# Autocorrelation cross-attention in the frequency domain plus top-two mixture of experts

A Trainium2 kernel in raw Bass, and a series of changes to it. Each change is traced through the code, then its result is given.

The kernel normalises `x`, takes `x` and the context to the frequency domain with table matmuls, correlates queries with keys, keeps the four best shifts per head and adds the gated attention output to `x`. It then normalises again, routes each token to two of eight experts and sums the expert outputs through `acc` into `o_sb`. Each engine runs its own queue, and only counting semaphores order one queue against another. The 27 full chunks and the split first four and last ones go through `hidden`, `gelu`, `lead_of_hidden`, `rest_of_hidden` and `project`, with two `hid` buffers, three `hidh`/`hidl` slots and counts given by `unit(n, half)`. Expert weights pass through the three-slot ring `we_sb` and are split into `weh` and `wel`, while the eight PSUM banks are handed from one stage to the next.

## The inputs

The reference program's inputs, by name, type and shape:

~~~text
x: float32 [16, 56, 128]
ctx_1024: float32 [16, 1500, 128]
g_xattn: float32 [1]
g_ffn: float32 [1]
L0_xattn_Wq: float32 [128, 128]
L0_xattn_bq: float32 [128]
L0_xattn_Wk: float32 [128, 128]
L0_xattn_bk: float32 [128]
L0_xattn_Wv: float32 [128, 128]
L0_xattn_bv: float32 [128]
L0_xattn_Wo: float32 [128, 128]
L0_xattn_bo: float32 [128]
L0_ffn_W1: float32 [8, 128, 512]
L0_ffn_b1: float32 [8, 512]
L0_ffn_W2: float32 [8, 512, 128]
L0_ffn_b2: float32 [8, 128]
L0_ffn_Wr: float32 [128, 8]
L0_ffn_br: float32 [8]
~~~

## The kernel

This version passes the check below.

~~~python
from contextlib import ExitStack
import numpy as np
import concourse.bass as bass
from concourse import mybir
F32 = mybir.dt.float32
F32R = mybir.dt.float32r
BF16 = mybir.dt.bfloat16
ALU = mybir.AluOpType
ACT = mybir.ActivationFunctionType
AX = mybir.AxisListType
B, L, D = 16, 56, 128
NH = 16
DK = D // NH
TOP = 4
LF = L + 8 - TOP
FILL, TAKEN = 3.0e38, -3.0e38
E, H = 8, 512
ROUTES = 3
HC = H // D
RING = 3
FILL = 13
SLOTS = 3
NT = B // 2
PT = 2 * L
NF = L // 2 + 1
SP = 2 * NF
PS = 2 * SP
HT = NT // 2
HS = HT * PS
TOK = HT * PT
EPS = 1e-5
A_FWD = 0
TAB_A = A_FWD + PS
B_SUM = 0
B_INV = B_SUM + NH
B_MASK = B_INV + L
B_FWD1 = B_MASK + 2 * NH
B_IOTA = B_FWD1 + SP
B_OUT = B_IOTA + L
B_ID = B_OUT + PT
B_REP = B_ID + D
B_OWN = B_REP + D
TAB_B = B_OWN + NT
P_B2, P_B1, P_WR = 0, E, E + E * HC
PCOLS = P_WR + E
def tables():
    pos, freq, part = np.arange(L), np.arange(NF), np.arange(D)
    angle = 2 * np.pi * ((pos[:, None] * freq[None, :]) % L) / L
    cos, sin = np.cos(angle), np.sin(angle)
    fwd = np.concatenate([cos, sin], 1)
    both = np.where((freq == 0) | (freq == L // 2), 1.0, 2.0)[:, None]
    a, b = np.zeros((PT, TAB_A)), np.zeros((D, TAB_B))
    a[:L, A_FWD:A_FWD + SP] = fwd
    a[L:PT, A_FWD + SP:A_FWD + PS] = fwd
    b[:, B_SUM:B_SUM + NH] = part[:, None] // DK == np.arange(NH)
    back = np.concatenate([both * cos.T, both * sin.T]) / L
    for n in range(2):
        rows = slice(n * SP, (n + 1) * SP)
        b[rows, B_INV:B_INV + L] = back / DK
        b[rows, B_MASK + n * NH:B_MASK + (n + 1) * NH] = 1.0
        b[rows, B_OUT + n * L:B_OUT + (n + 1) * L] = back
    b[:L, B_FWD1:B_FWD1 + SP] = fwd
    b[:, B_IOTA:B_IOTA + L] = pos
    b[:, B_ID:B_ID + D] = np.eye(D)
    b[:, B_REP:B_REP + D] = part[:, None] % NH == part[None, :] // DK
    b[:, B_OWN:B_OWN + NT] = part[:, None] // NH == np.arange(NT)
    return a.astype(np.float32), b.astype(np.float32)
def build(nc, x, tab_ctx, w_attn, bias_rows, gates, shared_rows, cols, w_experts, tab_b, out, route_dram):
    with ExitStack() as stack:
        def sb(name, shape, dt=F32):
            return stack.enter_context(nc.sbuf_tensor(name, shape, dt))
        def sem(name):
            return stack.enter_context(nc.semaphore(name))
        ta_c = sb("ta_c", [PT, TAB_A + NT * D])
        ta = ta_c[:, 0:TAB_A]
        c_sb = ta_c[:, TAB_A:TAB_A + NT * D].rearrange("p (i d) -> p i d", d=D)
        tb = sb("tb", [D, TAB_B])
        x_sb = sb("x_sb", [PT, NT, D])
        wa_sb = sb("wa_sb", [D, 4, D])
        rows_sb = sb("rows_sb", [1, 3, D])
        shared = sb("shared", [PT, D + E])
        g_sb = sb("g_sb", [D, 2])
        col_sb = sb("col_sb", [D, PCOLS])
        we_sb = sb("we_sb", [D, RING, 2, H])
        filler = sb("filler", [D, 512], BF16)
        dc = sb("dc", [1, NT])
        tanh_g = sb("tanh_g", [D, 2])
        xres = sb("xres", [PT, NT, D])
        minus_half = sb("minus_half", [PT, HT])
        stat = sb("stat", [PT, NT, 6])
        mv = sb("mv", [PT, NT, 2])
        var = sb("var", [PT, NT])
        rstd = sb("rstd", [PT, NT])
        shift = sb("shift", [PT, NT])
        xn = sb("xn", [PT, NT, D])
        cf = sb("cf", [D, 2, HS])
        xf = sb("xf", [D, 2, HS])
        kf = sb("kf", [D, 2, 2, HS])
        vf = sb("vf", [D, 2, 2, HS])
        prod = sb("prod", [D, 2, 2, HS])
        qk = sb("qk", [D, 2, HS])
        rsb = sb("rsb", [PS, NT, 2 * NH])
        corr_sb = sb("corr_sb", [D, 2, LF])
        top8 = sb("top8", [D, 2, 8])
        ntop = sb("ntop", [D, 2])
        cexp = sb("cexp", [D, 2, L])
        taken = sb("taken", [D, 2, LF])
        wraw = sb("wraw", [D, 2, L])
        wsum = sb("wsum", [D, 2])
        winv = sb("winv", [D, 2])
        wtau_t = sb("wtau_t", [L, 2, D])
        wown = sb("wown", [D, 2, NT, SP])
        tw = sb("tw", [D, 2, 2, HS])
        of = sb("of", [D, 2, HS])
        y_sb = sb("y_sb", [PS, NT, D])
        x2 = sb("x2", [PT, NT, D])
        logit = sb("logit", [PT, NT, E])
        ltop = sb("ltop", [PT, NT, 8])
        ldif = sb("ldif", [PT, NT, E])
        lmask = sb("lmask", [PT, NT, E])
        ltanh = sb("ltanh", [PT, NT, E])
        lnum = sb("lnum", [PT, NT, E])
        lden = sb("lden", [PT, NT, E])
        lrec = sb("lrec", [PT, NT, E])
        lexp = sb("lexp", [PT, NT, E])
        lsum = sb("lsum", [PT, NT])
        linv = sb("linv", [PT, NT])
        route = sb("route", [PT, NT, E])
        route_t = sb("route_t", [E, 2, TOK])
        route_b = sb("route_b", [D, ROUTES, 2, TOK])
        centre = sb("centre", [D, D])
        wrc = sb("wrc", [D, E])
        xth = sb("xth", [D, 2, TOK], F32R)
        xtl = sb("xtl", [D, 2, TOK], F32R)
        weh = sb("weh", [D, E, 2, H], F32R)
        wel = sb("wel", [D, E, 2, H], F32R)
        hid = prod[:, :, :, :].rearrange("p k a s -> p (k a s)")[:, 0:4 * TOK].rearrange("p (s a t) -> p s a t", s=2, a=2)
        hidh = sb("hidh", [D, SLOTS, 2, TOK], F32R)
        hidl = sb("hidl", [D, SLOTS, 2, TOK], F32R)
        scaled = kf[:, :, 0, 0:TOK]
        acc = cf[:, :, 0:TOK]
        x2t = xf[:, :, 0:TOK]
        o_sb = vf[:, :, 1, 0:TOK]
        bank = stack.enter_context(nc.psum_tensor("bank", [D, 8, 512], F32))
        ident = tb[:, B_ID:B_ID + D]
        in_tb, in_wa = sem("in_tb"), sem("in_wa")
        in_c = [sem(f"in_c{half}") for half in range(2)]
        in_x = [sem(f"in_x{half}") for half in range(2)]
        in_rows, in_g, in_shared, in_cols = sem("in_rows"), sem("in_g"), sem("in_shared"), sem("in_cols")
        in_we = [sem(f"in_we{e}") for e in range(E)]
        dve, pool = sem("dve_done"), sem("pool_done")
        warm_ok, dc_ok, half_ok = sem("filler_cleared"), sem("length_in_row"), sem("exponent_ready")
        stat_ok, var_ok, rstd_ok, norm_ok = sem("statistics"), sem("variances"), sem("deviations_inverted"), sem("norm_factors")
        xn_v, xn_s = sem("xn_by_vector"), sem("xn_by_scalar")
        c_spec, cf_ok = sem("context_spectra"), sem("context_spectra_in_sbuf")
        x_spec, xf_ok = sem("x_spectra"), sem("x_spectra_in_sbuf")
        k_proj, v_proj, q_proj = sem("k_projected"), sem("v_projected"), sem("q_projected")
        k_ok, v_ok = sem("k_in_sbuf"), sem("v_in_sbuf")
        qk_mul, qk_ok, heads, rsb_ok = sem("queries_times_keys"), sem("cross_spectra"), sem("head_sums"), sem("head_sums_in_sbuf")
        corr, ntop_ok, cexp_ok = sem("correlations"), sem("top_found"), sem("correlation_exponentials")
        wraw_ok, wt_mm, wt_ok = sem("shift_weights"), sem("shift_weights_transposed"), sem("shift_weights_t_in_sbuf")
        ws_mm, wown_ok, wrep = sem("weight_spectra"), sem("weight_spectra_in_their_columns"), sem("weight_spectra_repeated")
        of_mul, of_ok = sem("weights_times_values"), sem("output_spectra")
        y_mm, y_ok, attn, x2_ok = sem("y_products"), sem("y_in_sbuf"), sem("attention_out"), sem("x2_ready")
        tanh_ok, xres_ok = sem("gates_ready"), sem("residual_with_bias")
        xt_mm, xth_ok, xt_ok = sem("x2_transposed"), sem("x2_lead"), sem("x2_split")
        centre_ok, wrc_mm, wrc_ok = sem("centring_matrix_ready"), sem("router_centred"), sem("router_centred_in_sbuf")
        logit_mm, ldif_ok, ltanh_ok = sem("logits"), sem("logit_differences"), sem("logit_tanh")
        route_ok, route_mm, route_sb, route_out = sem("routes"), sem("routes_transposed"), sem("routes_in_sbuf"), sem("routes_in_dram")
        in_route = [sem(f"route_weights_{e}") for e in range(E)]
        lead_s, lead_p, we_split = sem("weights_lead_by_scalar"), sem("weights_lead_by_pool"), sem("weights_split")
        h_mm, gelu_ok, hid_hi, hid_ok = sem("hidden_products"), sem("gelu_done"), sem("hidden_lead"), sem("hidden_split")
        x2t_mm, x2t_ok, x2_in = sem("x2_turned"), sem("x2_turned_in_sbuf"), sem("x2_in_the_sum")
        y_expert, scaled_ok, acc_ok = sem("expert_products"), sem("expert_taken"), sem("experts_summed")
        sum_ok, stored = sem("sum_complete"), sem("stored")
        BY_VECTOR = (2, 3)
        LEAD_BY_SCALAR, EARLY = 2, 3
        PIECE = 128
        LAST = E * HC - 1
        def spectra(t):
            return t.rearrange("p (b s f) -> p b s f", s=2, f=NF)
        def tiled(t):
            return t.rearrange("p (i d) -> p i d", d=D)
        def normalised(i, times):
            half, j = i // HT, i % HT
            if j < BY_VECTOR[times]:
                return xn_v, times * 2 * BY_VECTOR[0] + half * BY_VECTOR[times] + j + 1
            by_scalar = [HT - n for n in BY_VECTOR]
            return xn_s, times * 2 * by_scalar[0] + half * by_scalar[times] + j - BY_VECTOR[times] + 1
        def unit(n, half):
            if n < HC:
                return n + 1 + HC * half
            return n + HC + 1 + (half if n == LAST else 0)
        SPLITS = [2 * (H // PIECE if e < EARLY else 1) for e in range(E)]
        def split(experts):
            return sum(SPLITS[:experts])
        BOTH = slice(0, 2)
        HALF = (slice(0, 1), slice(1, 2))
        def add_products(engine, products, out_, done):
            p = products.rearrange("p k (b s f) -> p b k s f", s=2, f=NF)
            engine.tensor_tensor(spectra(out_), p[:, :, :, 0, :], p[:, :, :, 1, :], ALU.add).then_inc(done, 1)
        block = stack.enter_context(nc.Block())
        @block.sync
        def _(sp):
            mid = TAB_A + HT * D
            sp.dma_start(x_sb[:, 0:HT, :], x[:, 0:HT, :]).then_inc(in_x[0], 16)
            sp.dma_start(ta_c[:, 0:mid], tab_ctx[:, 0:mid]).then_inc(in_c[0], 16)
            sp.dma_start(wa_sb[:, :, :], w_attn).then_inc(in_wa, 16)
            sp.dma_start(tb[:, :], tab_b).then_inc(in_tb, 16)
            def load_expert(e):
                if e >= RING:
                    sp.wait_ge(we_split, split(e - RING + 1))
                sp.dma_start(we_sb[:, e % RING, :, :], w_experts[e]).then_inc(in_we[e], 16)
            for e in range(RING + EARLY):
                load_expert(e)
            sp.wait_ge(route_sb, 2)
            sp.dma_start(route_dram, route_t[:, :, :]).then_inc(route_out, 16)
            sp.wait_ge(route_out, 16)
            for e in range(E):
                if e >= ROUTES:
                    sp.wait_ge(scaled_ok, 2 * (e - ROUTES + 1))
                sp.dma_start(route_b[:, e % ROUTES, :, :], route_dram[e:e + 1].broadcast_to([D, 2, TOK])).then_inc(in_route[e], 16)
                if e >= 1 and e + RING + EARLY - 1 < E:
                    load_expert(e + RING + EARLY - 1)
            for half in range(2):
                sp.wait_ge(sum_ok, half + 1)
                sp.dma_start(out[:, half, :], o_sb[:, half, :]).then_inc(stored, 16)
            sp.wait_ge(stored, 32)
        @block.gpsimd
        def _(gp):
            gp.dma_start(rows_sb[:, :, :], bias_rows).then_inc(in_rows, 16)
            gp.memset(minus_half[:, :], -0.5).then_inc(half_ok, 1)
            gp.wait_ge(half_ok, 1)
            def invert(times, half):
                tiles = slice(half * HT, (half + 1) * HT)
                gp.wait_ge(var_ok, 2 * times + half + 1)
                gp.tensor_tensor(rstd[:, tiles], var[:, tiles], minus_half[:, :], ALU.pow).then_inc(rstd_ok, 1)
            def rest(e, k):
                for at in range(0, H, PIECE):
                    gp.tensor_tensor(wel[:, e, k, at:at + PIECE], we_sb[:, e % RING, k, at:at + PIECE],
                                     weh[:, e, k, at:at + PIECE].bitcast(F32), ALU.subtract).then_inc(we_split, 1)
            def residual(half):
                tiles = slice(half * HT, (half + 1) * HT)
                gp.wait_ge(in_x[half], 16)
                gp.tensor_tensor(xres[:, tiles, :], x_sb[:, tiles, :], shared[:, 0:D].unsqueeze(1).broadcast_to([PT, HT, D]),
                                 ALU.add).then_inc(xres_ok, 1)
            invert(0, 0)
            invert(0, 1)
            gp.wait_ge(in_shared, 16)
            gp.wait_ge(tanh_ok, 1)
            gp.tensor_scalar(shared[:, 0:D], shared[:, 0:D], tanh_g[0:PT, 0:1], None, ALU.mult).then_inc(pool, 1)
            gp.wait_ge(pool, 1)
            residual(0)
            residual(1)
            gp.wait_ge(in_tb, 16)
            gp.tensor_scalar(centre[:, :], ident, 1.0 / D, None, ALU.subtract).then_inc(centre_ok, 1)
            for e in range(LEAD_BY_SCALAR):
                gp.wait_ge(in_we[e], 16)
                for k in range(2):
                    gp.wait_ge(lead_s, 2 * e + k + 1)
                    rest(e, k)
            def lead(e, k):
                gp.tensor_copy(weh[:, e, k, :], we_sb[:, e % RING, k, :]).then_inc(lead_p, 1)
                gp.wait_ge(lead_p, 2 * (e - LEAD_BY_SCALAR) + k + 1)
            for e in range(LEAD_BY_SCALAR, EARLY):
                gp.wait_ge(in_we[e], 16)
                for k in range(2):
                    lead(e, k)
                    rest(e, k)
            invert(1, 0)
            invert(1, 1)
            gp.wait_ge(route_ok, 1)
            def add_expert(e):
                for half in range(2):
                    gp.wait_ge(scaled_ok, 2 * e + half + 1)
                    gp.tensor_tensor(acc[:, half, :], acc[:, half, :], scaled[:, half, :], ALU.add).then_inc(acc_ok, 1)
                    if e == 1:
                        gp.wait_ge(x2t_ok, half + 1)
                        gp.wait_ge(acc_ok, half + 1)
                        gp.tensor_tensor(acc[:, half, :], acc[:, half, :], x2t[:, half, :], ALU.add).then_inc(x2_in, 1)
                        gp.wait_ge(x2_in, half + 1)
            for e in range(EARLY, E):
                gp.wait_ge(in_we[e], 16)
                for k in range(2):
                    lead(e, k)
                    gp.tensor_tensor(wel[:, e, k, :], we_sb[:, e % RING, k, :], weh[:, e, k, :].bitcast(F32),
                                     ALU.subtract).then_inc(we_split, 1)
                if e >= 5:
                    add_expert(e - 4)
            for e in range(E - 4, E - 1):
                add_expert(e)
        @block.scalar
        def _(act):
            act.dma_start(x_sb[:, HT:NT, :], x[:, HT:NT, :]).then_inc(in_x[1], 16)
            act.dma_start(ta_c[:, TAB_A + HT * D:], tab_ctx[:, TAB_A + HT * D:]).then_inc(in_c[1], 16)
            act.preload_act_table(ACT.Exp)
            act.dma_start(g_sb[:, :], gates.broadcast_to([D, 2])).then_inc(in_g, 16)
            act.dma_start(shared[:, :], shared_rows.broadcast_to([PT, D + E])).then_inc(in_shared, 16)
            act.dma_start(col_sb[:, :], cols).then_inc(in_cols, 16)
            def normalise(src, times, half):
                act.wait_ge(norm_ok, 2 * times + half + 1)
                if times == 1:
                    act.wait_ge(x2_ok, half + 1)
                for i in range(half * HT + BY_VECTOR[times], (half + 1) * HT):
                    act.activation(xn[:, i, :], src[:, i, :], ACT.Identity, bias=shift[:, i:i + 1],
                                   scale=rstd[:, i:i + 1]).then_inc(xn_s, 1)
            def context_spectra(half):
                act.wait_ge(c_spec, half + 1)
                act.copy(cf[:, half, :], bank[:, half, 0:HS]).then_inc(cf_ok, 1)
            def x_spectra(half):
                act.wait_ge(x_spec, half + 1)
                act.copy(xf[:, half, :], bank[:, 2 + half, 0:HS]).then_inc(xf_ok, 1)
            def take(projected, first, spectrum, negated, done, half):
                act.wait_ge(projected, half + 1)
                src, changed = bank[:, first + half, 0:HS], spectra(spectrum[:, half, 1, :])
                act.copy(spectrum[:, half, 0, :], src)
                act.copy(changed[:, :, negated, :], spectra(src)[:, :, 1 - negated, :])
                act.activation(changed[:, :, 1 - negated, :], spectra(src)[:, :, negated, :], ACT.Copy,
                               scale=-1.0).then_inc(done, 1)
            def lead(e, k):
                act.wait_ge(in_we[e], 16)
                act.copy(weh[:, e, k, :], we_sb[:, e % RING, k, :]).then_inc(lead_s, 1)
            def exponentials(t):
                act.wait_ge(ntop_ok, t + 1)
                act.activation(cexp[:, t, :], corr_sb[:, t, 0:L], ACT.Exp, bias=ntop[:, t:t + 1]).then_inc(cexp_ok, 1)
            def weights_turned(t):
                act.wait_ge(wt_mm, t + 1)
                act.copy(wtau_t[:, t, :], bank[0:L, 6 + t, 0:D]).then_inc(wt_ok, 1)
            def gated(half):
                act.wait_ge(y_mm, half + 1)
                act.activation(y_sb[:, half * HT:(half + 1) * HT, :], tiled(bank[0:PS, 4 + half, :]), ACT.Copy,
                               scale=tanh_g[0:PS, 0:1]).then_inc(y_ok, 1)
            def attended(half):
                act.wait_ge(stat_ok, NT + HT * (half + 1))
                act.copy(x2[:, half * HT:(half + 1) * HT, :], tiled(bank[0:PT, half, :])).then_inc(x2_ok, 1)
            def attended_turned(half):
                act.wait_ge(x2t_mm, half + 1)
                act.copy(x2t[:, half, :], bank[:, 4 + half, 0:TOK]).then_inc(x2t_ok, 1)
            def lead_of_tokens(half):
                act.wait_ge(xt_mm, half + 1)
                act.copy(xth[:, half, :], bank[:, 6 + half, 0:TOK]).then_inc(xth_ok, 1)
            def gelu(n, halves):
                last = halves.stop - 1
                act.wait_ge(h_mm, unit(n, last))
                if n >= 2:
                    act.wait_ge(hid_ok, unit(n - 2, last))
                act.activation(hid[:, n % 2, halves, :], bank[:, 2 * (n % 2):2 * (n % 2) + 2, 0:TOK][:, halves, :], ACT.Gelu,
                               bias=col_sb[:, P_B1 + n:P_B1 + n + 1]).then_inc(gelu_ok, 1)
            def lead_of_hidden(n, halves):
                last = halves.stop - 1
                act.wait_ge(gelu_ok, unit(n, last))
                if n >= SLOTS:
                    act.wait_ge(y_expert, unit(n - SLOTS, last))
                act.copy(hidh[:, n % SLOTS, halves, :], hid[:, n % 2, halves, :]).then_inc(hid_hi, 1)
            def chunk(n, halves):
                gelu(n, halves)
                lead_of_hidden(n, halves)
            act.wait_ge(in_g, 16)
            act.activation(tanh_g[:, :], g_sb[:, :], ACT.Tanh).then_inc(tanh_ok, 1)
            normalise(x_sb, 0, 0)
            context_spectra(0)
            context_spectra(1)
            normalise(x_sb, 0, 1)
            x_spectra(0)
            take(k_proj, 4, kf, 1, k_ok, 0)
            x_spectra(1)
            take(k_proj, 4, kf, 1, k_ok, 1)
            lead(0, 0)
            lead(0, 1)
            take(v_proj, 0, vf, 0, v_ok, 0)
            exponentials(0)
            take(v_proj, 0, vf, 0, v_ok, 1)
            weights_turned(0)
            lead(1, 0)
            exponentials(1)
            lead(1, 1)
            weights_turned(1)
            act.preload_act_table(ACT.Gelu)
            gated(0)
            attended(0)
            act.wait_ge(wrc_mm, 1)
            act.copy(wrc[:, :], bank[:, 6, 0:E]).then_inc(wrc_ok, 1)
            gated(1)
            normalise(x2, 1, 0)
            attended_turned(0)
            lead_of_tokens(0)
            attended(1)
            attended_turned(1)
            chunk(0, HALF[0])
            gelu(1, HALF[0])
            normalise(x2, 1, 1)
            lead_of_hidden(1, HALF[0])
            gelu(2, HALF[0])
            lead_of_tokens(1)
            lead_of_hidden(2, HALF[0])
            chunk(3, HALF[0])
            chunk(0, HALF[1])
            chunk(1, HALF[1])
            act.wait_ge(ldif_ok, 1)
            act.activation(ltanh[:, :, :], ldif[:, :, :], ACT.Tanh, scale=0.5).then_inc(ltanh_ok, 1)
            chunk(2, HALF[1])
            chunk(3, HALF[1])
            for n in range(HC, LAST):
                chunk(n, BOTH)
            chunk(LAST, HALF[0])
            chunk(LAST, HALF[1])
        @block.vector
        def _(ve):
            count = [0]
            def mark(instruction):
                count[0] += 1
                instruction.then_inc(dve, 1)
            def settle():
                ve.wait_ge(dve, count[0])
            def link(instruction):
                mark(instruction)
                settle()
            def moments(src, half):
                for i in range(HT):
                    ve.bn_stats(stat[:, half * HT + i, :], src[:, i, :]).then_inc(stat_ok, 1)
            def variances(times, half):
                tiles = slice(half * HT, (half + 1) * HT)
                ve.wait_ge(stat_ok, NT * times + HT * (half + 1))
                for i in range(half * HT, (half + 1) * HT):
                    mark(ve.bn_aggr(mv[:, i, :], stat[:, i, :]))
                settle()
                ve.tensor_scalar(var[:, tiles], mv[:, tiles, 1], EPS, None, ALU.add).then_inc(var_ok, 1)
            def normalise(src, times, half):
                tiles = slice(half * HT, (half + 1) * HT)
                ve.wait_ge(rstd_ok, 2 * times + half + 1)
                ve.scalar_tensor_tensor(out=shift[:, tiles], in0=mv[:, tiles, 0], scalar=-1.0, in1=rstd[:, tiles],
                                        op0=ALU.mult, op1=ALU.mult).then_inc(norm_ok, 1)
                if times == 1:
                    ve.wait_ge(x2_ok, half + 1)
                    ve.wait_ge(x_spec, half + 1)
                for i in range(half * HT, half * HT + BY_VECTOR[times]):
                    ve.tensor_scalar(xn[:, i, :], src[:, i, :], mv[:, i, 0:1], rstd[:, i:i + 1],
                                     ALU.subtract, ALU.mult).then_inc(xn_v, 1)
            def multiply(a, pair, products, multiplied):
                return ve.tensor_tensor(products, a.unsqueeze(1).broadcast_to([D, 2, HS]), pair, ALU.mult).then_inc(multiplied, 1)
            def scores(half):
                ve.wait_ge(q_proj, half + 1)
                ve.wait_ge(k_ok, half + 1)
                multiply(bank[:, 6 + half, 0:HS], kf[:, half, :, :], prod[:, half, :, :], qk_mul)
                ve.wait_ge(qk_mul, half + 1)
                add_products(ve, prod[:, half, :, :], qk[:, half, :], qk_ok)
            def head_sums(half):
                ve.wait_ge(heads, half + 1)
                tiles = slice(half * HT, (half + 1) * HT)
                ve.tensor_tensor(rsb[:, tiles, :].rearrange("p i (n h) -> p i n h", n=2),
                                 bank[0:PS, 2 + half, 0:HT * NH].rearrange("p (i h) -> p i h", h=NH)
                                 .unsqueeze(2).broadcast_to([PS, HT, 2, NH]),
                                 tb[0:PS, B_MASK:B_MASK + 2 * NH].rearrange("p (n h) -> p n h", n=2)
                                 .unsqueeze(1).broadcast_to([PS, HT, 2, NH]), ALU.mult).then_inc(rsb_ok, 1)
            def shift_weights(t):
                ve.wait_ge(corr, t + 1)
                mark(ve.max(top8[:, t, :], bank[:, 4 + t, 0:L]))
                mark(ve.tensor_copy(corr_sb[:, t, 0:L], bank[:, 4 + t, 0:L]))
                settle()
                ve.tensor_scalar(ntop[:, t:t + 1], top8[:, t, 0:1], -1.0, None, ALU.mult).then_inc(ntop_ok, 1)
                link(ve.memset(top8[:, t, TOP:8], FILL))
                link(ve.match_replace(taken[:, t, :], top8[:, t, :], corr_sb[:, t, :], TAKEN))
                ve.wait_ge(cexp_ok, t + 1)
                ve.scalar_tensor_tensor(out=wraw[:, t, :], in0=taken[:, t, 0:L], scalar=TAKEN, in1=cexp[:, t, :],
                                        op0=ALU.is_equal, op1=ALU.mult).then_inc(wraw_ok, 1)
            def weight_sum(t):
                ve.wait_ge(wraw_ok, t + 1)
                link(ve.tensor_reduce(wsum[:, t:t + 1], wraw[:, t, :], AX.X, ALU.add))
                mark(ve.reciprocal(winv[:, t:t + 1], wsum[:, t:t + 1]))
            def own_columns(t):
                settle()
                ve.wait_ge(ws_mm, t + 1)
                ve.scalar_tensor_tensor(out=wown[:, t, :, :], in0=bank[:, 4 + t, 0:SP].unsqueeze(1).broadcast_to([D, NT, SP]),
                                        scalar=winv[:, t:t + 1],
                                        in1=tb[:, B_OWN:B_OWN + NT].unsqueeze(2).broadcast_to([D, NT, SP]),
                                        op0=ALU.mult, op1=ALU.mult).then_inc(wown_ok, 1)
            def weighted(half):
                ve.wait_ge(wrep, half + 1)
                ve.wait_ge(v_ok, half + 1)
                multiply(bank[:, 2 + half, 0:HS], vf[:, half, :, :], tw[:, half, :, :], of_mul)
            def output_spectra(half):
                ve.wait_ge(of_mul, half + 1)
                add_products(ve, tw[:, half, :, :], of[:, half, :], of_ok)
            def rest_of_tokens(half):
                ve.wait_ge(xth_ok, half + 1)
                ve.tensor_tensor(xtl[:, half, :], bank[:, 6 + half, 0:TOK], xth[:, half, :].bitcast(F32), ALU.subtract).then_inc(xt_ok, 1)
            def rest_of_hidden(n, halves):
                last = halves.stop - 1
                ve.wait_ge(hid_hi, unit(n, last))
                if n >= SLOTS:
                    ve.wait_ge(y_expert, unit(n - SLOTS, last))
                ve.tensor_tensor(hidl[:, n % SLOTS, halves, :], hid[:, n % 2, halves, :],
                                 hidh[:, n % SLOTS, halves, :].bitcast(F32), ALU.subtract).then_inc(hid_ok, 1)
            def logit_differences():
                ve.wait_ge(in_shared, 16)
                ve.wait_ge(logit_mm, 2)
                link(ve.tensor_tensor(logit[:, :, :].rearrange("p (h i) e -> p h i e", h=2),
                                      bank[0:PT, 4:6, 0:HT * E].rearrange("p h (i e) -> p h i e", e=E),
                                      rstd[:, :].rearrange("p (h i) -> p h i", h=2).unsqueeze(3).broadcast_to([PT, 2, HT, E]), ALU.mult))
                link(ve.tensor_tensor(logit[:, :, :], logit[:, :, :], shared[:, D:D + E].unsqueeze(1).broadcast_to([PT, NT, E]), ALU.add))
                for i in range(NT):
                    mark(ve.max(ltop[:, i, :], logit[:, i, :]))
                settle()
                ve.tensor_tensor(ldif[:, :, :], ltop[:, :, 0:1].broadcast_to([PT, NT, E]), logit[:, :, :],
                                 ALU.subtract).then_inc(ldif_ok, 1)
                mark(ve.tensor_tensor(lmask[:, :, :], logit[:, :, :], ltop[:, :, 1:2].broadcast_to([PT, NT, E]), ALU.is_ge))
            def chosen():
                ve.wait_ge(ltanh_ok, 1)
                mark(ve.tensor_scalar(lnum[:, :, :], ltanh[:, :, :], -1.0, 1.0, ALU.mult, ALU.add))
                link(ve.tensor_scalar(lden[:, :, :], ltanh[:, :, :], 1.0, None, ALU.add))
                link(ve.reciprocal(lrec[:, :, :], lden[:, :, :]))
                mark(ve.tensor_tensor(lexp[:, :, :], lnum[:, :, :], lrec[:, :, :], ALU.mult))
            def routes():
                settle()
                link(ve.tensor_tensor(lexp[:, :, :], lexp[:, :, :], lmask[:, :, :], ALU.mult))
                link(ve.tensor_reduce(lsum[:, :], lexp[:, :, :], AX.X, ALU.add))
                link(ve.reciprocal(linv[:, :], lsum[:, :]))
                ve.scalar_tensor_tensor(out=route[:, :, :], in0=lexp[:, :, :], scalar=tanh_g[0:PT, 1:2],
                                        in1=linv[:, :].unsqueeze(2).broadcast_to([PT, NT, E]),
                                        op0=ALU.mult, op1=ALU.mult).then_inc(route_ok, 1)
            def take_expert(e, half):
                ve.wait_ge(y_expert, unit(HC * e + HC - 1, half))
                if e >= 2:
                    ve.wait_ge(acc_ok, 2 * (e - 2) + half + 1)
                ve.wait_ge(in_route[e], 16)
                into = acc if e == 0 else scaled
                ve.scalar_tensor_tensor(out=into[:, half, :], in0=bank[:, 6 - 2 * (e % 2) + half, 0:TOK],
                                        scalar=col_sb[:, P_B2 + e:P_B2 + e + 1], in1=route_b[:, e % ROUTES, half, :],
                                        op0=ALU.add, op1=ALU.mult).then_inc(scaled_ok, 1)
            ve.memset(filler[:, :], 0.0).then_inc(warm_ok, 1)
            ve.memset(dc[:, :], float(L)).then_inc(dc_ok, 1)
            for t in range(2):
                ve.memset(corr_sb[:, t, L:LF], FILL)
            ve.wait_ge(in_x[0], 16)
            moments(x_sb[:, 0:HT, :], 0)
            variances(0, 0)
            ve.wait_ge(in_x[1], 16)
            moments(x_sb[:, HT:NT, :], 1)
            variances(0, 1)
            normalise(x_sb, 0, 0)
            normalise(x_sb, 0, 1)
            ve.wait_ge(in_tb, 16)
            scores(0)
            scores(1)
            head_sums(0)
            shift_weights(0)
            head_sums(1)
            weight_sum(0)
            own_columns(0)
            shift_weights(1)
            weight_sum(1)
            weighted(0)
            output_spectra(0)
            own_columns(1)
            weighted(1)
            ve.wait_ge(attn, 1)
            moments(tiled(bank[0:PT, 0, :]), 0)
            output_spectra(1)
            variances(1, 0)
            normalise(x2, 1, 0)
            ve.wait_ge(attn, 2)
            moments(tiled(bank[0:PT, 1, :]), 1)
            variances(1, 1)
            rest_of_tokens(0)
            normalise(x2, 1, 1)
            rest_of_hidden(0, HALF[0])
            logit_differences()
            rest_of_hidden(1, HALF[0])
            rest_of_tokens(1)
            rest_of_hidden(2, HALF[0])
            rest_of_hidden(3, HALF[0])
            rest_of_hidden(0, HALF[1])
            rest_of_hidden(1, HALF[1])
            chosen()
            rest_of_hidden(2, HALF[1])
            routes()
            rest_of_hidden(3, HALF[1])
            for half in range(2):
                ve.wait_ge(route_mm, half + 1)
                ve.tensor_copy(route_t[:, half, :], bank[0:E, 4 + half, 0:TOK]).then_inc(route_sb, 1)
            takes = {HC * (e + 1) + 1 + half: [(e, half)] for e in range(1, E - 2) for half in range(2)}
            takes.update({2 * HC - 1: [(0, 0)], 2 * HC: [(0, 1)], HC * (E - 1) + 1: [(E - 2, 0), (E - 2, 1)]})
            for n in range(HC, LAST):
                rest_of_hidden(n, BOTH)
                for e, half in takes.get(n, ()):
                    take_expert(e, half)
            rest_of_hidden(LAST, HALF[0])
            rest_of_hidden(LAST, HALF[1])
            for half in range(2):
                take_expert(E - 1, half)
                ve.wait_ge(scaled_ok, 2 * (E - 1) + half + 1)
                ve.wait_ge(acc_ok, 2 * (E - 2))
                ve.tensor_tensor(o_sb[:, half, :], acc[:, half, :], scaled[:, half, :], ALU.add).then_inc(sum_ok, 1)
        @block.tensor
        def _(pe):
            def keep_busy(k, into):
                for _ in range(k):
                    pe.matmul(bank[:, into, :], filler[:, 0:D], filler[:, :], start=True, stop=True)
            def open_projection(k, first, half):
                pe.matmul(spectra(bank[:, first + half, 0:HS])[:, :, 0, 0], rows_sb[:, k, :], dc[:, :],
                          start=True, stop=False, skip_group_check=True)
            def to_spectra(src, first, i):
                return pe.matmul(bank[:, first + i // HT, (i % HT) * PS:(i % HT + 1) * PS], src[:, i, :],
                                 ta[:, A_FWD:A_FWD + PS], start=(i % HT == 0), stop=(i % HT == HT - 1),
                                 skip_group_check=True)
            def context_spectra(half):
                pe.wait_ge(in_c[0], 16)
                pe.wait_ge(in_c[half], 16)
                for i in range(half * HT, (half + 1) * HT):
                    mm = to_spectra(c_sb, 0, i)
                mm.then_inc(c_spec, 1)
            def x_spectra(half):
                for i in range(half * HT, (half + 1) * HT):
                    pe.wait_ge(*normalised(i, 0))
                    mm = to_spectra(xn, 2, i)
                mm.then_inc(x_spec, 1)
            def project_spectra(k, first, src, projected, half):
                pe.matmul(bank[:, first + half, 0:HS], wa_sb[:, k, :], src[:, half, :], start=False, stop=True,
                          skip_group_check=True).then_inc(projected, 1)
            def keys(half):
                pe.wait_ge(cf_ok, half + 1)
                project_spectra(1, 4, cf, k_proj, half)
            def queries(half):
                pe.wait_ge(xf_ok, half + 1)
                project_spectra(0, 6, xf, q_proj, half)
            def values(half):
                pe.wait_ge(cf_ok, half + 1)
                open_projection(2, 0, half)
                project_spectra(2, 0, cf, v_proj, half)
            def head_sums(half):
                pe.wait_ge(qk_ok, half + 1)
                for i in range(HT):
                    mm = pe.matmul(bank[0:PS, 2 + half, i * NH:(i + 1) * NH], qk[:, half, i * PS:(i + 1) * PS],
                                   tb[:, B_SUM:B_SUM + NH], start=(i == 0), stop=(i == HT - 1), skip_group_check=True)
                mm.then_inc(heads, 1)
            def correlations(t):
                pe.wait_ge(rsb_ok, t + 1)
                for j in range(HT):
                    mm = pe.matmul(bank[32 * j:32 * j + 32, 4 + t, 0:L], rsb[:, HT * t + j, :], tb[0:PS, B_INV:B_INV + L],
                                   start=True, stop=True, skip_group_check=True, tile_position=(0, 32 * j))
                mm.then_inc(corr, 1)
            def weights_turned(t):
                pe.wait_ge(wraw_ok, t + 1)
                pe.transpose(bank[0:L, 6 + t, 0:D], wraw[:, t, :], ident).then_inc(wt_mm, 1)
            def weight_spectra(t):
                pe.wait_ge(wt_ok, t + 1)
                pe.matmul(bank[:, 4 + t, 0:SP], wtau_t[:, t, :], tb[0:L, B_FWD1:B_FWD1 + SP], start=True, stop=True).then_inc(ws_mm, 1)
            def repeated(t):
                pe.wait_ge(wown_ok, t + 1)
                pe.matmul(bank[:, 2 + t, 0:HS], tb[:, B_REP:B_REP + D], wown[:, t, :, :].rearrange("p b f -> p (b f)"),
                          start=True, stop=True).then_inc(wrep, 1)
            def add_residual(half):
                pe.wait_ge(xres_ok, half + 1)
                pe.wait_ge(v_ok, half + 1)
                pe.matmul(bank[0:PT, half, :], ident[0:PT, 0:PT],
                          xres[:, half * HT:(half + 1) * HT, :].rearrange("p i d -> p (i d)"), start=True, stop=False)
            def output_products(half):
                pe.wait_ge(of_ok, half + 1)
                for i in range(HT):
                    mm = pe.matmul(bank[0:PS, 4 + half, i * D:(i + 1) * D], of[:, half, i * PS:(i + 1) * PS], wa_sb[:, 3, :],
                                   start=(i == 0), stop=(i == HT - 1), skip_group_check=True)
                mm.then_inc(y_mm, 1)
            def attention(half):
                pe.wait_ge(y_ok, half + 1)
                pe.matmul(bank[0:PT, half, :], tb[0:PS, B_OUT:B_OUT + PT],
                          y_sb[:, half * HT:(half + 1) * HT, :].rearrange("p i d -> p (i d)"), start=False, stop=True).then_inc(attn, 1)
            def centred_router():
                pe.wait_ge(centre_ok, 1)
                pe.wait_ge(in_cols, 16)
                pe.matmul(bank[:, 6, 0:E], centre[:, :], col_sb[:, P_WR:P_WR + E], start=True, stop=True).then_inc(wrc_mm, 1)
            def attended_turned(half):
                pe.wait_ge(x2_ok, half + 1)
                for i in range(HT):
                    mm = pe.transpose(bank[:, 4 + half, i * PT:(i + 1) * PT], x2[:, half * HT + i, :], ident[0:PT, 0:PT])
                mm.then_inc(x2t_mm, 1)
            def logits(half):
                pe.wait_ge(wrc_ok, 1)
                pe.wait_ge(x2t_ok, half + 1)
                for i in range(HT):
                    mm = pe.matmul(bank[0:PT, 4 + half, i * E:(i + 1) * E], x2t[:, half, i * PT:(i + 1) * PT], wrc[:, :],
                                   start=(i == 0), stop=(i == HT - 1), skip_group_check=True)
                mm.then_inc(logit_mm, 1)
            def tokens_turned(half):
                pe.wait_ge(wrc_ok, 1)
                for i in range(half * HT, (half + 1) * HT):
                    pe.wait_ge(*normalised(i, 1))
                    mm = pe.transpose(bank[:, 6 + half, (i % HT) * PT:(i % HT + 1) * PT], xn[:, i, :], ident[0:PT, 0:PT])
                mm.then_inc(xt_mm, 1)
            def hidden(n, halves):
                e, c, slot, last = n // HC, n % HC, n % 2, halves.stop - 1
                if c == 0:
                    pe.wait_ge(we_split, split(e) + SPLITS[e] // 2)
                if n >= 2:
                    pe.wait_ge(gelu_ok, unit(n - 2, last))
                cols_ = slice(c * D, (c + 1) * D)
                operands = ((weh, xth), (wel, xth), (weh, xtl))
                for k, (w, t) in enumerate(operands):
                    for half in range(halves.start, halves.stop):
                        if n == 0:
                            pe.wait_ge(xt_ok if k == 2 else xth_ok, half + 1)
                        mm = pe.matmul(bank[:, 2 * slot + half, 0:TOK], w[:, e, 0, cols_], t[:, half, :],
                                       start=(k == 0), stop=(k == 2))
                mm.then_inc(h_mm, 1)
            def turn_routes():
                pe.wait_ge(route_ok, 1)
                for i in range(NT):
                    at = (i % HT) * PT
                    mm = pe.transpose(bank[0:E, 4 + i // HT, at:at + PT], route[:, i, :], ident[0:PT, 0:PT])
                    if i % HT == HT - 1:
                        mm.then_inc(route_mm, 1)
            def project(n, halves):
                e, c, slot, last = n // HC, n % HC, n % SLOTS, halves.stop - 1
                if c == 0:
                    pe.wait_ge(we_split, split(e + 1))
                    if e == 1:
                        pe.wait_ge(route_sb, 2)
                    if e >= 2:
                        pe.wait_ge(scaled_ok, 2 * (e - 1))
                w_of = lambda w: w[:, e, 1, c * D:(c + 1) * D]
                operands = ((weh, hidh), (wel, hidh), (weh, hidl))
                for k, (w, t) in enumerate(operands):
                    pe.wait_ge(hid_ok if k == 2 else hid_hi, unit(n, last))
                    for half in range(halves.start, halves.stop):
                        mm = pe.matmul(bank[:, 6 - 2 * (e % 2) + half, 0:TOK], w_of(w), t[:, slot, half, :],
                                       start=(c == 0 and k == 0), stop=(c == HC - 1 and k == 2))
                mm.then_inc(y_expert, 1)
            pe.wait_ge(warm_ok, 1)
            keep_busy(FILL, 3)
            context_spectra(0)
            context_spectra(1)
            pe.wait_ge(dc_ok, 1)
            pe.wait_ge(in_rows, 16)
            for half in range(2):
                open_projection(0, 6, half)
                open_projection(1, 4, half)
            x_spectra(0)
            pe.wait_ge(in_wa, 16)
            keys(0)
            queries(0)
            x_spectra(1)
            keys(1)
            queries(1)
            pe.wait_ge(in_tb, 16)
            head_sums(0)
            values(0)
            correlations(0)
            values(1)
            head_sums(1)
            weights_turned(0)
            correlations(1)
            add_residual(0)
            weight_spectra(0)
            repeated(0)
            weights_turned(1)
            add_residual(1)
            weight_spectra(1)
            output_products(0)
            repeated(1)
            attention(0)
            centred_router()
            output_products(1)
            attended_turned(0)
            attention(1)
            tokens_turned(0)
            logits(0)
            attended_turned(1)
            hidden(0, HALF[0])
            hidden(1, HALF[0])
            logits(1)
            hidden(2, HALF[0])
            project(0, HALF[0])
            tokens_turned(1)
            hidden(3, HALF[0])
            project(1, HALF[0])
            hidden(0, HALF[1])
            project(2, HALF[0])
            hidden(1, HALF[1])
            project(3, HALF[0])
            hidden(2, HALF[1])
            project(0, HALF[1])
            hidden(3, HALF[1])
            project(1, HALF[1])
            hidden(4, BOTH)
            project(2, HALF[1])
            turn_routes()
            hidden(5, BOTH)
            project(3, HALF[1])
            for n in range(HC, LAST):
                if n + 2 < LAST:
                    hidden(n + 2, BOTH)
                elif n + 2 == LAST:
                    hidden(LAST, HALF[0])
                    hidden(LAST, HALF[1])
                project(n, BOTH)
            project(LAST, HALF[0])
            project(LAST, HALF[1])
def kernel(**inputs):
    import numpy as _np
    import concourse.bacc as _bacc
    from concourse import mybir as _mybir
    from concourse.bass_utils import run_bass_kernel_spmd as _run
    a = {n: _np.asarray(v) for n, v in inputs.items()}
    att, ffn = (lambda n: a["L0_xattn_" + n]), (lambda n: a["L0_ffn_" + n])
    def token_tiles(t):
        return t.reshape(NT, PT, D).transpose(1, 0, 2)
    w1 = ffn("W1").reshape(E, D, 1, H)
    w2 = ffn("W2").reshape(E, HC, D, D).transpose(0, 2, 1, 3).reshape(E, D, 1, H)
    tab_a, tab_b = tables()
    laid = {
        "x": token_tiles(a["x"]),
        "tab_ctx": _np.concatenate([tab_a, token_tiles(a["ctx_1024"][:, :L]).reshape(PT, NT * D)], 1),
        "w_attn": _np.stack([att("Wq"), att("Wk"), att("Wv"), att("Wo")], 1),
        "bias_rows": _np.stack([att("bq"), att("bk"), att("bv")])[None],
        "gates": _np.stack([a["g_xattn"], a["g_ffn"]], 1),
        "shared_rows": _np.concatenate([att("bo"), ffn("br")])[None],
        "cols": _np.concatenate([ffn("b2").T, ffn("b1").reshape(E * HC, D).T, ffn("Wr")], 1),
        "w_experts": _np.concatenate([w1, w2], 2),
        "tab_b": tab_b,
    }
    nc = _bacc.Bacc("TRN2", target_bir_lowering=False, num_devices=1)
    arrays, args = {}, []
    for name, v in laid.items():
        v = _np.ascontiguousarray(v)
        arrays[f"in_{name}"] = v
        args.append(nc.dram_tensor(f"in_{name}", v.shape, _mybir.dt.from_np(v.dtype), kind="ExternalInput").ap())
    out = nc.dram_tensor("out_0", (D, 2, TOK), _mybir.dt.float32, kind="ExternalOutput").ap()
    route = nc.dram_tensor("route_scratch", (E, 2, TOK), _mybir.dt.float32, kind="Internal").ap()
    build(nc, *args, out, route)
    got = _run(nc, [arrays], core_ids=[0]).results[0]["out_0"]
    return got.reshape(D, B * L).T.reshape(B, L, D)
~~~

## The check

Each version is built for the chip and then run in the instruction-level simulator with its race detector on. The run must end, and the outputs must be finite and agree with the reference within bounds. A version can fail by a data race (a PSUM bank conflict among them), a semaphore race, a deadlock, NaN or inf, wrong values, a read of memory that it has not written, or a refusal by the build. The simulator fills memory that was never written with NaN and refuses most reads of bytes that still belong to an earlier tile.

## Change 1, to the kernel above

~~~diff
--- before.py
+++ after.py
@@ -18,7 +18,7 @@
 ROUTES = 3
 HC = H // D
 RING = 3
-FILL = 13
+FILL_FIRST, FILL_SECOND = 7, 5
 SLOTS = 3
 NT = B // 2
 PT = 2 * L
@@ -174,7 +174,7 @@
         y_expert, scaled_ok, acc_ok = sem("expert_products"), sem("expert_taken"), sem("experts_summed")
         sum_ok, stored = sem("sum_complete"), sem("stored")
         BY_VECTOR = (2, 3)
-        LEAD_BY_SCALAR, EARLY = 2, 3
+        LEAD_BY_SCALAR = 2
         PIECE = 128
         LAST = E * HC - 1
         def spectra(t):
@@ -191,7 +191,7 @@
             if n < HC:
                 return n + 1 + HC * half
             return n + HC + 1 + (half if n == LAST else 0)
-        SPLITS = [2 * (H // PIECE if e < EARLY else 1) for e in range(E)]
+        SPLITS = [2 * (H // PIECE if e < LEAD_BY_SCALAR else 1) for e in range(E)]
         def split(experts):
             return sum(SPLITS[:experts])
         BOTH = slice(0, 2)
@@ -211,7 +211,7 @@
                 if e >= RING:
                     sp.wait_ge(we_split, split(e - RING + 1))
                 sp.dma_start(we_sb[:, e % RING, :, :], w_experts[e]).then_inc(in_we[e], 16)
-            for e in range(RING + EARLY):
+            for e in range(RING + LEAD_BY_SCALAR):
                 load_expert(e)
             sp.wait_ge(route_sb, 2)
             sp.dma_start(route_dram, route_t[:, :, :]).then_inc(route_out, 16)
@@ -220,8 +220,8 @@
                 if e >= ROUTES:
                     sp.wait_ge(scaled_ok, 2 * (e - ROUTES + 1))
                 sp.dma_start(route_b[:, e % ROUTES, :, :], route_dram[e:e + 1].broadcast_to([D, 2, TOK])).then_inc(in_route[e], 16)
-                if e >= 1 and e + RING + EARLY - 1 < E:
-                    load_expert(e + RING + EARLY - 1)
+                if e >= 1 and e + RING + LEAD_BY_SCALAR - 1 < E:
+                    load_expert(e + RING + LEAD_BY_SCALAR - 1)
             for half in range(2):
                 sp.wait_ge(sum_ok, half + 1)
                 sp.dma_start(out[:, half, :], o_sb[:, half, :]).then_inc(stored, 16)
@@ -259,18 +259,17 @@
                 for k in range(2):
                     gp.wait_ge(lead_s, 2 * e + k + 1)
                     rest(e, k)
-            def lead(e, k):
-                gp.tensor_copy(weh[:, e, k, :], we_sb[:, e % RING, k, :]).then_inc(lead_p, 1)
-                gp.wait_ge(lead_p, 2 * (e - LEAD_BY_SCALAR) + k + 1)
-            for e in range(LEAD_BY_SCALAR, EARLY):
-                gp.wait_ge(in_we[e], 16)
-                for k in range(2):
-                    lead(e, k)
-                    rest(e, k)
             invert(1, 0)
             invert(1, 1)
             gp.wait_ge(route_ok, 1)
-            def add_expert(e):
+            for e in range(LEAD_BY_SCALAR, E):
+                gp.wait_ge(in_we[e], 16)
+                for k in range(2):
+                    gp.tensor_copy(weh[:, e, k, :], we_sb[:, e % RING, k, :]).then_inc(lead_p, 1)
+                    gp.wait_ge(lead_p, 2 * (e - LEAD_BY_SCALAR) + k + 1)
+                    gp.tensor_tensor(wel[:, e, k, :], we_sb[:, e % RING, k, :], weh[:, e, k, :].bitcast(F32),
+                                     ALU.subtract).then_inc(we_split, 1)
+            for e in range(1, E - 1):
                 for half in range(2):
                     gp.wait_ge(scaled_ok, 2 * e + half + 1)
                     gp.tensor_tensor(acc[:, half, :], acc[:, half, :], scaled[:, half, :], ALU.add).then_inc(acc_ok, 1)
@@ -279,16 +278,6 @@
                         gp.wait_ge(acc_ok, half + 1)
                         gp.tensor_tensor(acc[:, half, :], acc[:, half, :], x2t[:, half, :], ALU.add).then_inc(x2_in, 1)
                         gp.wait_ge(x2_in, half + 1)
-            for e in range(EARLY, E):
-                gp.wait_ge(in_we[e], 16)
-                for k in range(2):
-                    lead(e, k)
-                    gp.tensor_tensor(wel[:, e, k, :], we_sb[:, e % RING, k, :], weh[:, e, k, :].bitcast(F32),
-                                     ALU.subtract).then_inc(we_split, 1)
-                if e >= 5:
-                    add_expert(e - 4)
-            for e in range(E - 4, E - 1):
-                add_expert(e)
         @block.scalar
         def _(act):
             act.dma_start(x_sb[:, HT:NT, :], x[:, HT:NT, :]).then_inc(in_x[1], 16)
@@ -360,8 +349,8 @@
             normalise(x_sb, 0, 0)
             context_spectra(0)
             context_spectra(1)
+            x_spectra(0)
             normalise(x_sb, 0, 1)
-            x_spectra(0)
             take(k_proj, 4, kf, 1, k_ok, 0)
             x_spectra(1)
             take(k_proj, 4, kf, 1, k_ok, 1)
@@ -369,11 +358,11 @@
             lead(0, 1)
             take(v_proj, 0, vf, 0, v_ok, 0)
             exponentials(0)
-            take(v_proj, 0, vf, 0, v_ok, 1)
             weights_turned(0)
             lead(1, 0)
+            lead(1, 1)
             exponentials(1)
-            lead(1, 1)
+            take(v_proj, 0, vf, 0, v_ok, 1)
             weights_turned(1)
             act.preload_act_table(ACT.Gelu)
             gated(0)
@@ -725,14 +714,15 @@
                                        start=(c == 0 and k == 0), stop=(c == HC - 1 and k == 2))
                 mm.then_inc(y_expert, 1)
             pe.wait_ge(warm_ok, 1)
-            keep_busy(FILL, 3)
-            context_spectra(0)
-            context_spectra(1)
+            keep_busy(FILL_FIRST, 3)
             pe.wait_ge(dc_ok, 1)
             pe.wait_ge(in_rows, 16)
             for half in range(2):
                 open_projection(0, 6, half)
                 open_projection(1, 4, half)
+            keep_busy(FILL_SECOND, 3)
+            context_spectra(0)
+            context_spectra(1)
             x_spectra(0)
             pe.wait_ge(in_wa, 16)
             keys(0)
@@ -744,19 +734,19 @@
             head_sums(0)
             values(0)
             correlations(0)
-            values(1)
             head_sums(1)
             weights_turned(0)
             correlations(1)
-            add_residual(0)
             weight_spectra(0)
+            values(1)
             repeated(0)
             weights_turned(1)
-            add_residual(1)
+            add_residual(0)
             weight_spectra(1)
             output_products(0)
             repeated(1)
             attention(0)
+            add_residual(1)
             centred_router()
             output_products(1)
             attended_turned(0)
~~~

The change defers expert 2's split past `route_ok`, puts all Pool splits before the expert sums, divides the filler matmuls, and reorders scalar and tensor calls. Two things are to be checked: whether the waits on `we_split`, `scaled_ok` and `acc_ok` among loads, splits and sums form no cycle, and whether the moved `values(1)` and `add_residual` calls keep banks 0 and 1 correctly handed over.

`SPLITS` is now 8, 8 and six times 2, so `split(1)` to `split(5)` are 8, 16, 18, 20 and 22. Loads 3 to 7 wait for these, each for the expert that held its ring slot. `route_ok` needs no chunk past expert 0's. Load 7 also stands behind `scaled_ok` 2, given by `take_expert(0, ...)`, which has no `acc_ok` wait and follows chunk 8, whose `hidden` needs `we_split` 17. All splits therefore finish without any sum. Pool then needs `scaled_ok` 3 from `take_expert(1, 0)`, which has no `acc_ok` wait; of the `take_expert` calls only `take_expert(2, 0)` waits for `acc_ok` 1. There is no cycle.

Bank 1 passes from `context_spectra(1)` by `cf_ok` 2 to `values(1)`, by `v_proj` 2 to `take`, by `v_ok` 2 to `add_residual(1)`, then to `attention(1)` with `start=False`. Between those last two the tensor queue writes banks 6, 5 and 4; between `add_residual(0)` and `attention(0)`, banks 5, 4 and 3. `FILL` is again 3.0e38 in both the `corr_sb` padding and `top8`, so they still match.

Verdict: it passes the check.

Result: the version passed the check.

## Change 2, on top of change 1

~~~diff
--- before.py
+++ after.py
@@ -720,9 +720,6 @@
             for half in range(2):
                 open_projection(0, 6, half)
                 open_projection(1, 4, half)
-            keep_busy(FILL_SECOND, 3)
-            context_spectra(0)
-            context_spectra(1)
             x_spectra(0)
             pe.wait_ge(in_wa, 16)
             keys(0)
@@ -734,6 +731,7 @@
             head_sums(0)
             values(0)
             correlations(0)
+            values(1)
             head_sums(1)
             weights_turned(0)
             correlations(1)
~~~

The change removes the second filler run and both `context_spectra` calls from the tensor queue, and adds a `values(1)` call before `head_sums(1)` while the later one stays. Two things are to be checked: whether `c_spec` reaches the counts that the scalar `context_spectra` waits for, and whether bank 1 and `v_proj` stay right for `take` with both `values(1)` calls.

`c_spec` is incremented only at the end of the tensor queue's `context_spectra(half)`. With both calls gone it stays 0, while the scalar `context_spectra(0)` waits for 1 before the copy that gives `cf_ok`. `keys(0)` waits for `cf_ok` 1, so both queues would stop.

Two `values(1)` calls take `v_proj` to 3, and the second reopens bank 1 waiting only for `cf_ok` 2, unordered against `take`. Both calls lie behind `keys(0)`, so they are not reached.

The removed calls also held `pe.wait_ge(in_c[0], 16)`, the tensor queue's only wait for `ta`, columns 0 to 115 of `ta_c`, which an SP load of 628 columns fills. `x_spectra(0)` stands ahead of `keys(0)`. Its first matmul waits for `xn_v` 1 and reads `ta[:, A_FWD:A_FWD + PS]`. The chain behind `xn_v` runs through `in_x`, the statistics and `rstd_ok`, never through `in_c[0]`. The Trainium skill, under "DMA: Bandwidth & Descriptors", says that only the full 16 means the data landed. This read of `ta_c` is unordered with its load, and the tensor queue reaches it before it stalls.

Verdict: it fails with a data race.

Result: the version failed with a data race.

~~~text
RaceCondition: Single-core race (core 0)
READ(ta_c) without proper synchronization with prior op WRITE(ta_c) that updates in_c0 to 16, but this READ only waited on in_c0 >= 0. The prior op is SDMA packets on HWDGE queue of SP (qSPDynamicHW) engines 0,1,2,3,4,5,6,7,8,9,10,11,12,13,14,15 (#1 on engine 0).
Prior Instruction I-53 :  SP DMACopy out=[dt.float32@ta_c_set:[[1140, 112], [1, 628]]] in=[dt.float32@in_tab_ctx_set:[[1140, 112], [1, 628]]] queue=qSPDynamicHW mode=Copy oob_is_err=True cce_op=AluOpType.bypass single_packet=False ant_dge_precooked=True  update:S[in_c0]+=16
[cut]
~~~

## Change 3, to the kernel above

~~~diff
--- before.py
+++ after.py
@@ -354,7 +354,8 @@
                 act.copy(hidh[:, n % SLOTS, halves, :], hid[:, n % 2, halves, :]).then_inc(hid_hi, 1)
             def chunk(n, halves):
                 gelu(n, halves)
-                lead_of_hidden(n, halves)
+                if n >= HC:
+                    lead_of_hidden(n, halves)
             act.wait_ge(in_g, 16)
             act.activation(tanh_g[:, :], g_sb[:, :], ACT.Tanh).then_inc(tanh_ok, 1)
             normalise(x_sb, 0, 0)
@@ -389,10 +390,8 @@
             chunk(0, HALF[0])
             gelu(1, HALF[0])
             normalise(x2, 1, 1)
-            lead_of_hidden(1, HALF[0])
             gelu(2, HALF[0])
             lead_of_tokens(1)
-            lead_of_hidden(2, HALF[0])
             chunk(3, HALF[0])
             chunk(0, HALF[1])
             chunk(1, HALF[1])
@@ -486,6 +485,11 @@
                 ve.tensor_tensor(xtl[:, half, :], bank[:, 6 + half, 0:TOK], xth[:, half, :].bitcast(F32), ALU.subtract).then_inc(xt_ok, 1)
             def rest_of_hidden(n, halves):
                 last = halves.stop - 1
+                if n < HC:
+                    ve.wait_ge(gelu_ok, unit(n, last))
+                    if n >= SLOTS:
+                        ve.wait_ge(y_expert, unit(n - SLOTS, last))
+                    ve.tensor_copy(hidh[:, n % SLOTS, halves, :], hid[:, n % 2, halves, :]).then_inc(hid_hi, 1)
                 ve.wait_ge(hid_hi, unit(n, last))
                 if n >= SLOTS:
                     ve.wait_ge(y_expert, unit(n - SLOTS, last))
~~~

The change moves the `hidh` copies for `n < HC` from the scalar engine into `rest_of_hidden` on the vector engine, with both engines incrementing `hid_hi`. Two things are to be checked: whether the vector copy's `gelu_ok` and `y_expert` waits ensure a ready `hid` and a free `hidh` slot, and whether `hid_hi` reaches `unit(n, last)` only once that chunk's copy has finished.

The vector copy for chunk `n` waits for `gelu_ok` at `unit(n, last)`, so its half of `hid[:, n % 2]` is written. Chunks 0, 1 and 2 take three fresh slots. Chunk 3 reuses slot 0 after `y_expert` 1 or 5, which is `project(0, ...)` of the same half. Scalar's chunk 4 reuses slot 1 after `y_expert` 6, which is `project(1, HALF[1])`. The source is ready and the slot is free.

The vector copies should give `hid_hi` 1 to 8, and scalar's first increment, in `lead_of_hidden(4, BOTH)`, should be 9. That scalar copy needs `h_mm` 9, `hid_ok` 7, `gelu_ok` 9 and `y_expert` 6. `hid_ok` 7 puts it after the seventh vector copy, but none of the four depends on the eighth, chunk 3 half 1, which stands behind `routes()` on vector. `hidden(4, BOTH)` and `project(1, HALF[1])` are both queued ahead of `project(3, HALF[1])`. Scalar can therefore raise `hid_hi` from 7 to 8. The vector wait for `unit(3, 1)`, 8, can be met by either engine, and pass with chunk 3's `hidh` unfinished.

Verdict: it fails with a semaphore race.

Result: the version failed with a semaphore race.

~~~text
SemaphoreRace: DVE (I-700) waits for semaphore $185 hidden_lead >= 8, which can be met by DVE (I-698) (incremented it to 8) and also by Activation (I-324) (incremented it to 9): on hardware the wait may pass after either.
~~~
